# A change to a kernel

A Trainium2 kernel in raw Bass. Each change is traced through the code before it is run; then its result is given, and at the end why.

## The inputs

From the reference program:

~~~python
kernel_name = 'mk_metaformer_d2_conv_nhwc1024_r4_0cff22'
~~~

The reference program's inputs, by name, type and shape:

~~~text
x: float32 [4, 24, 16, 256]
L0_conv_W_qkv: float32 [256, 768]
L0_conv_W_proj: float32 [256, 256]
L0_conv_b_proj: float32 [256]
L0_ffn_gate_w: float32 [256, 8]
L0_ffn_gate_b: float32 [8]
L0_ffn_w1: float32 [8, 256, 1024]
L0_ffn_b1: float32 [8, 1024]
L0_ffn_w2: float32 [8, 1024, 256]
L0_ffn_b2: float32 [8, 256]
L1_conv_W_qkv: float32 [256, 768]
L1_conv_W_proj: float32 [256, 256]
L1_conv_b_proj: float32 [256]
L1_ffn_router_w: float32 [256, 8]
L1_ffn_W1: float32 [8, 256, 1344]
L1_ffn_b1: float32 [8, 1344]
L1_ffn_W2: float32 [8, 672, 256]
L1_ffn_b2: float32 [8, 256]
~~~

## The kernel

This version passes the check below. Parts that the changes do not touch are left out, as marked.

~~~python
from contextlib import ExitStack
import concourse.bass as bass
from concourse import mybir
F32 = mybir.dt.float32
F32R = mybir.dt.float32r
BF16 = mybir.dt.bfloat16
F16 = mybir.dt.float16
I32 = mybir.dt.int32
ALU = mybir.AluOpType
ACT = mybir.ActivationFunctionType
AX = mybir.AxisListType
P = 128
B, N, PIX, C = 4, 24, 16, 256
BN = B * N
TOKENS = B * N * PIX
TILES = TOKENS // P
KC = C // P
HEADS, HD = 16, 16
HPH = P // HD
GROUP = 4
HGROUPS = HEADS // GROUP
NPT = P // PIX
E, TOPK = 8, 2
PAIRS = TILES * TOPK
ACT_TILES = 8
MAX_BLOCKS = (TOKENS * TOPK + E * (P - 1)) // P
MIN_BLOCKS = TOKENS * TOPK // P
TABLE = MAX_BLOCKS + 3
TAB = MAX_BLOCKS + MAX_BLOCKS % 2
ROW_CHUNKS = 4
BUSY_LOAD, BUSY_TOP, BUSY_LIST, BUSY_GATHER, BUSY_LAYER, BUSY_LAST, BUSY_CHUNK = 18, 28, 16, 12, 4, 4, 5
XT_BANKS = (2, 3, 7, 0, 1, 4)
# ... lines 33 to 35 left out
SEED_ROWS = 4
V_BANKS = (6, 7, 4)
FOLD_MM, FOLD = 3, 7
# ... lines 39 to 44 stand in the diff
        self.kt = full + int(tail > 0)
        self.hidden = full * P + tail
        self.tiles = (slice(0, first_tiles), slice(first_tiles, self.kt))
        self.seed_wide = wide + (0 if tail else C)
FFN = [Ffn(wide=1024, full=8, tail=0, first_tiles=4, chunk=512), Ffn(wide=1344, full=5, tail=32, first_tiles=2, chunk=336)]
STACK_LOW, STACK_BIAS_LOW, STACK_ROWS = 64, 96, 98
WORDS = [KC * f.wide + f.kt * C for f in FFN]
SLOT_WORDS = max(WORDS)
SEED_WIDE = max(f.seed_wide for f in FFN)
LN_EPS = (1e-6, 1e-5)
class LayerSems:
    def __init__(self, sem, L):
# ... lines 57 to 59 left out
        self.std = sem(f"std_{L}")
        self.rstd = sem(f"rstd_{L}")
# ... lines 62 to 83 left out
        self.xn2 = sem(f"xn2_{L}")
        self.lg = sem(f"lg_{L}")
# ... lines 86 to 92 stand in the diff
        self.tab = sem(f"tab_{L}")
        self.seeded = sem(f"seeded_{L}")
# ... lines 95 to 121 left out
def metaformer(nc, x, conv_w, ffn_w, out):
    with ExitStack() as ctx:
        def sb(name, shape, dt=F32):
            return ctx.enter_context(nc.sbuf_tensor(name, shape, dt))
        def sem(name):
            return ctx.enter_context(nc.semaphore(name))
        banks = ctx.enter_context(nc.psum_tensor("banks", [P, 8, 512], F32))
        bank = [banks[:, i, :] for i in range(8)]
        w_hi = sb("w_hi", [P, SLOTS, SLOT_WORDS], F32R)
        w_lo = sb("w_lo", [P, SLOTS, SLOT_WORDS], F32R)
# ... lines 132 to 154 stand in the diff
        gated_bias = sb("gated_bias", [P, C])
        one_rows = sb("one_rows", [P, P])
        wroute = sb("wroute", [P, KC, E])
        broute = sb("broute", [P, E])
# ... lines 159 to 173 left out
        std = sb("std", [P, TILES])
        eps_col = sb("eps_col", [P, 2])
        rstd = sb("rstd", [P, TILES])
        less_mean = sb("less_mean", [P, TILES])
        xn2 = raw[:, 1, 0:TILES * C].rearrange("p (i c) -> p i c", i=TILES)
        logits = sb("logits", [P, TILES, E])
        all_ones = sb("all_ones", [P, P])
        b_col = sb("b_col", [P, KC])
# ... lines 182 to 210 stand in the diff
        tab_pieces = sb("tab_pieces", [1, TABLE], I32)
        tab_blocks = sb("tab_blocks", [1, 1], I32)
        id_sb = sb("id_sb", [P, 2, TAB])
        gather_tab = sb("gather_tab", [P, TABLE], I32)
        scatter_tab = sb("scatter_tab", [P, TABLE], I32)
        gate_tab = sb("gate_tab", [P, TABLE])
        xg = expert_io[:, 0:2 * C]
        y_rows = region_b[:, KC * TOKENS - PAIRS * P // 2:KC * TOKENS - PAIRS * P // 2 + 2 * C]
# ... lines 219 to 222 left out
        gcol = sb("gcol", [P, 1], I32)
        scol = sb("scol", [P, 4], I32)
# ... lines 225 to 227 left out
        other_batch = sb("other_batch", [B, GROUP, BN], BF16)
        after_or_at = sb("after_or_at", [P, P], BF16)
# ... lines 230 to 243 stand in the diff
        x_rows = x.rearrange("b n p c -> (b n p) c")
        out_rows = out.rearrange("b n p c -> (b n p) c")
# ... lines 246 to 255 left out
        x_part = sem("x_part")
        last_hot = sem("last_hot")
        stat = sem("stat")
        dve_chain = sem("dve_chain")
# ... lines 260 to 268 left out
        def wait_xn(eng, s, tiles):
            eng.wait_ge(s.xn, min(tiles, ACT_TILES))
            if tiles > ACT_TILES:
                eng.wait_ge(s.xn_dve, tiles - ACT_TILES)
# ... lines 273 to 277 left out
            return y_rows[:, half * C:(half + 1) * C]
        def y_sb(b):
# ... lines 280 to 289 stand in the diff
            with eng.Fori(begin, MIN_BLOCKS - end_less) as b:
                step(b)
            with eng.Fori(MIN_BLOCKS - end_less, MAX_BLOCKS - end_less) as b:
                with eng.If(b + end_less < blocks):
                    step(b)
                with eng.Else():
                    eng.nop()
        def block_loop(eng, step, lead, tab=None, gates=None):
# ... lines 298 to 302 left out
            if tab is not None:
                eng.wait_ge(tab, 3)
# ... lines 305 to 314 left out
        def for_pieces(eng, pieces, split):
            if pieces is None:
                return
            first, end = pieces
# ... lines 319 to 344 left out
        def _(sp):
            def load_x(L, src):
                v = src.rearrange("(i p) c -> p i c", p=P)
                s = lay[L]
                for done, a, b in zip(x_in, (0, 2, 4, 8), (2, 4, 8, TILES)):
                    sp.dma_start(xres[:, a:b, :], v[:, a:b, :]).then_inc(done, 16)
# ... lines 351 to 410 left out
            for L in range(2):
# ... lines 412 to 433 left out
                if L == 0:
                    load_conv(1)
                    sp.wait_ge(s.lg, 1)
# ... lines 437 to 443 left out
                if L == 0:
                    sp.wait_ge(s.w_lo, PIECES * E)
                    load_expert(1, 0, 0)
                    sp.wait_ge(s.tab, 2)
# ... lines 448 to 452 left out
            sp.wait_ge(lay[1].tab, 2)
# ... lines 454 to 456 left out
        def _(pool):
            cc = [0]
            def made(ins):
                cc[0] += 1
                ins.then_inc(made_seq, 1)
                pool.wait_ge(made_seq, cc[0])
# ... lines 463 to 471 left out
            made(pool.affine_select(out=in_batch[:, :], in_=in_batch[:, :], compare_op=ALU.is_ge, fill=0.0,
                                    base=0, pattern=[[1, BN]], channel_multiplier=-N))
            made(pool.affine_select(out=in_batch[:, :], in_=in_batch[:, :], compare_op=ALU.is_ge, fill=0.0,
                                    base=N - 1, pattern=[[-1, BN]], channel_multiplier=N))
            made(pool.memset(other_batch[:, :, :], 0.0))
            made(pool.affine_select(out=other_batch[:, :, :], in_=other_batch[:, :, :], compare_op=ALU.is_ge, fill=NEG,
                                    base=0, pattern=[[0, GROUP], [1, BN]], channel_multiplier=-N))
            made(pool.affine_select(out=other_batch[:, :, :], in_=other_batch[:, :, :], compare_op=ALU.is_ge, fill=NEG,
                                    base=N - 1, pattern=[[0, GROUP], [-1, BN]], channel_multiplier=N))
            pool.sem_inc(const_done, 1)
            made(pool.memset(after_or_at[:, :], -1.0))
            made(pool.affine_select(out=after_or_at[:, :], in_=after_or_at[:, :], compare_op=ALU.is_ge, fill=0.0,
                                    base=0, pattern=[[-1, P]], channel_multiplier=1))
# ... lines 485 to 502 stand in the diff
                w = WORDS[L] // PIECES
                for q in range(PIECES * SLOTS):
                    e, at = q // PIECES, slice((q % PIECES) * w, (q % PIECES + 1) * w)
                    pool.wait_ge(s.first_hi, q + 1)
                    if q == HELD_SPLIT:
                        pool.wait_ge(x_part, L + 1)
# ... lines 509 to 522 left out
                pool.wait_ge(s.tab, 1)
# ... lines 524 to 534 left out
                def scatter(b, rows, n):
# ... lines 536 to 541 left out
                    pool.indirect_dma_start(out=acc, out_offset=bass.IndirectOffsetOnAxis(ap=scol[:, n:n + 1], axis=0),
                                            in_=rows, in_offset=None, bounds_check=TOKENS - 1,
# ... lines 544 to 557 stand in the diff
                step(1, 1)
                with pool.Fori(2, MIN_BLOCKS - 2, 2) as b:
# ... lines 560 to 574 left out
        def _(act):
# ... lines 576 to 583 left out
            for L in range(2):
# ... lines 585 to 587 left out
                def deviations(g, second):
                    act.wait_ge(s.var, TILES * second + 4 * (g + 1))
                    nc.scalar.activation(std[:, 4 * g:4 * g + 4], mean_var[:, 4 * g:4 * g + 4, 1], ACT.Sqrt,
                                         bias=eps_col[:, second:second + 1]).then_inc(s.std, 1)
                def normalise(tiles):
                    act.wait_ge(s.rstd, tiles.start // 4 + 1)
                    for i in tiles:
                        nc.scalar.activation(xn[:, i, :], xres[:, i, :], ACT.Identity,
                                             bias=less_mean[:, i:i + 1], scale=rstd[:, i:i + 1]).then_inc(s.xn, 1)
# ... lines 597 to 661 left out
                for j in range(0, 8, 2):
# ... lines 663 to 666 left out
                                   bank[j % 4][0:BN, :].rearrange("p (h q d) -> p h q d", h=2, q=PIX)
                                   ).then_inc(s.o_act, 1)
# ... lines 669 to 675 stand in the diff
                    nc.scalar.copy(outT[:, j // 4, :, 4 * (j % 4):4 * (j % 4) + 4].rearrange("p n q -> p q n"),
# ... lines 677 to 679 left out
                for g in range(3):
                    deviations(g, 1)
                    if g == 2:
                        act.wait_ge(s.std, 6)
                        nc.scalar.activation(table_out[:, 2 * L + 1:2 * L + 2], std[:, 0:1], ACT.Exp)
                    act.wait_ge(s.rstd, 4 + g)
# ... lines 686 to 701 stand in the diff
                                   ).then_inc(s.bias_hot, 1)
# ... lines 703 to 710 left out
                def seed(b, e, pair):
                    chunks = slice(2 * pair, 2 * pair + 2)
                    act.wait_ge(seed_in, e + (E * L + 1))
                    if after(b, 1):
                        act.wait_ge((s.h, s.silu)[pair] if L else s.h, 2 * b)
# ... lines 716 to 773 left out
        def _(dve):
# ... lines 775 to 779 left out
            for L in range(2):
                s, f = lay[L], FFN[L]
                def chain(ins):
                    nchain[0] += 1
                    ins.then_inc(dve_chain, 1)
                    dve.wait_ge(dve_chain, nchain[0])
                def sums_of(tiles):
                    for i in tiles:
                        nc.vector.bn_stats(stats[:, i, :], xres[:, i, :]).then_inc(stat, 1)
                    nstat[0] += len(tiles)
                def stats_of(tiles):
                    dve.wait_ge(stat, nstat[0])
                    for i in tiles:
                        nc.vector.bn_aggr(mean_var[:, i, :], stats[:, i, :]).then_inc(s.var, 1)
                def reciprocals(g, second):
                    dve.wait_ge(s.std, 3 * second + g + 1)
                    tiles = slice(4 * g, 4 * g + 4)
                    chain(nc.vector.reciprocal(rstd[:, tiles], std[:, tiles]))
                    if 3 * second + g < 5:
                        less_means(g)
                def less_means(g):
                    tiles = slice(4 * g, 4 * g + 4)
                    nc.vector.scalar_tensor_tensor(out=less_mean[:, tiles], in0=mean_var[:, tiles, 0], scalar=-1.0,
                                                   in1=rstd[:, tiles], op0=ALU.mult, op1=ALU.mult).then_inc(s.rstd, 1)
# ... lines 804 to 856 left out
                for k in range(KC):
                    nc.vector.tensor_tensor(qmask[:, HPH * k:HPH * (k + 1), :],
                                            qk[:, 0, k, :].unsqueeze(1).to_broadcast([P, HPH, BN]),
                                            q_mask[:, :].unsqueeze(2).to_broadcast([P, HPH, BN]),
                                            ALU.mult).then_inc(s.qm, 1)
# ... lines 862 to 868 left out
                def sm_back(g):
                    dve.wait_ge(s.expd, g + 1)
                    chain(nc.vector.reciprocal(row_sum[:, heads(g)], row_sum[:, heads(g)]))
                    nc.vector.tensor_tensor(probs[:, heads(g), :], probs[:, heads(g), :],
                                            row_sum[:, heads(g)].unsqueeze(2).to_broadcast([BN, GROUP, BN]),
                                            ALU.mult).then_inc(s.attn, 1)
# ... lines 875 to 888 left out
                nc.vector.tensor_copy(b_logit[:, :], bank[5][:, KC * E:KC * E + E]).then_inc(fold, 1)
                dve.wait_ge(s.v, PIX)
                nc.vector.tensor_copy(v_logits[:, :, :], v_sb[:, :, C:C + E]).then_inc(fold, 1)
                for g in range(3):
                    tiles = slice(4 * g, 4 * g + 4)
                    nc.vector.tensor_tensor(xres[:, tiles, :], xres[:, tiles, :],
                                            bproj[:, :].unsqueeze(1).to_broadcast([P, 4, C]), ALU.add).then_inc(s.b_added, 1)
# ... lines 896 to 907 left out
                dve.wait_ge(s.std, 3)
# ... lines 909 to 911 left out
                def tiles_bc(a):
                    return a.unsqueeze(2).to_broadcast([P, TILES, E])
                def experts_bc(a):
# ... lines 915 to 1008 stand in the diff
                chain(nc.vector.tensor_reduce(blk_e[:, 0, :], blk_cmp[:, :, :], AX.X, ALU.add))
                chain(nc.vector.tensor_scalar(tab_e[:, :], blk_e[:, 0, :], float(E - 1), None, ALU.min))
                nc.vector.tensor_scalar(tab_blocks[:, :], endblk[0:1, E - 1:E], -float(MIN_BLOCKS), None, ALU.add
                                        ).then_inc(s.tab, 1)
                if L == 0:
                    dve.wait_ge(s.exp8, 2)
                    chain(nc.vector.tensor_reduce(small[:, 1, :], prob8[:, :, :], AX.X, ALU.add))
                else:
                    dve.wait_ge(s.exp8, 1)
                    chain(nc.vector.tensor_scalar(small[:, 1, :], small[:, 0, :], 1.0, None, ALU.add))
                chain(nc.vector.reciprocal(gate[:, 0, :], small[:, 1, :]))
                chain(nc.vector.tensor_tensor(gate[:, 1, :], small[:, 0, :], gate[:, 0, :], ALU.mult))
# ... lines 1021 to 1027 stand in the diff
                    dve.wait_ge(s.xT_hi, b + 1)
                    nc.vector.tensor_tensor(xT_lo[:, :, :], bank[7][:, 0:C].rearrange("p (k s) -> p k s", k=KC),
                                            xT_hi[:, :, :].bitcast(F32), ALU.subtract).then_inc(s.xT_lo, 1)
# ... lines 1031 to 1038 left out
                def gate_bias(b):
# ... lines 1040 to 1042 left out
                        dve.wait_ge(s.e_sb, b)
                    nc.vector.tensor_scalar(gated_bias[:, :], seed_row(L, e % SEED_ROWS)[:, f.wide:f.wide + C],
# ... lines 1045 to 1052 stand in the diff
                chain(nc.vector.tensor_scalar(due, tab_e[:, 3:TABLE], float(PIECES), float(PIECES * (SLOTS - 1)),
                                              ALU.mult, ALU.subtract))
                chain(nc.vector.tensor_tensor(due, due, free[:, 0:TABLE - 3], ALU.min))
                chain(nc.vector.tensor_tensor(tab_pieces[:, 0:TABLE - 3], due, done[:, 0:TABLE - 3], ALU.max))
                chain(nc.vector.tensor_scalar(id_sb[:, 1, :], id_sb[:, 0, :], -1.0, float(BIG_ROW), ALU.is_equal, ALU.mult))
                chain(nc.vector.tensor_tensor(scatter_tab[:, 0:TAB], id_sb[:, 0, :], id_sb[:, 1, :], ALU.add))
                def gates():
# ... lines 1060 to 1063 left out
                    nc.vector.tensor_tensor(gate_tab[:, 0:TAB], id_sb[:, 1, :], gatep[:, 2, :], ALU.add
                                            ).then_inc(s.tab, 1)
                    dve.wait_ge(s.tab, 3)
                def last_onehot(b, n):
                    nc.vector.scalar_tensor_tensor(out=last_rel[:, n, :], in0=tile_first[:, :], scalar=-1.0,
                                                   in1=col(id_sb[:, 0, :], b).to_broadcast([P, TILES]),
                                                   op0=ALU.mult, op1=ALU.add).then_inc(last_hot, 1)
                    dve.wait_ge(last_hot, 2 * n + 1)
                    nc.vector.tensor_tensor(last_hots[n], iota[:, :].unsqueeze(1).to_broadcast([P, TILES, P]),
                                            last_rel[:, n, :].unsqueeze(2).to_broadcast([P, TILES, P]),
                                            ALU.is_equal).then_inc(last_hot, 1)
# ... lines 1075 to 1136 left out
        def _(pe):
# ... lines 1138 to 1154 left out
            for L in range(2):
# ... lines 1156 to 1198 left out
                for v in range(2):
                    for m in range(KC):
                        for k in range(KC):
                            o = (KC * v + m) * BN
                            mm = pe.matmul(bank[5][:, o:o + BN], wqkv[:, k, v * C + m * P:v * C + (m + 1) * P],
# ... lines 1204 to 1213 left out
                for kd in range(KC):
                    for k in range(KC):
                        mm = pe.transpose(bank[5][:, (KC * kd + k) * P:(KC * kd + k + 1) * P],
                                          wproj[:, k, kd * P:(kd + 1) * P], ident[:, :])
                mm.then_inc(fold_mm, 1)
# ... lines 1219 to 1225 left out
                for k in range(KC):
                    mm = pe.matmul(bank[5][:, KC * E:KC * E + E], all_ones[:, :], b_route[:, k, :],
                                   start=(k == 0), stop=(k == KC - 1))
                mm.then_inc(fold_mm, 1)
# ... lines 1230 to 1236 left out
                for j in range(8):
# ... lines 1238 to 1240 left out
                    for h in (2 * j, 2 * j + 1):
                        o = (h - 2 * j) * C
                        mm = pe.matmul(bank[j % 4][0:BN, o:o + C], attnT[:, h, :], v_sb[:, :, h * HD:(h + 1) * HD],
                                       start=True, stop=True)
                    mm.then_inc(s.av_mm, 1)
                for j in range(8):
# ... lines 1247 to 1252 left out
                    for q in range(4):
                        mm = pe.transpose(bank[4 + j % 4][:, q * BN:(q + 1) * BN], o_sb[:, q0 + q, k * P:(k + 1) * P],
                                          ident[0:BN, 0:BN])
                    mm.then_inc(s.oT_mm, 1)
# ... lines 1257 to 1259 left out
                for j in range(6):
                    if j >= 4:
                        pe.wait_ge(s.attn, HGROUPS + j - 3)
                    for i in range(2):
                        n = NPT * (2 * j + i)
                        for k in range(KC):
                            mm = pe.matmul(bank[2 * (j % 4) + i][:, 0:C + E], outT[:, k, n:n + NPT, :], wproj[:, k, :],
                                           start=(k == 0), stop=(k == KC - 1))
# ... lines 1268 to 1286 stand in the diff
                    pe.matmul(bank[n][:, :], busy_in[:, :],
                              busy_in[:, :].unsqueeze(1).to_broadcast([P, 512 // P, P]), start=True, stop=True
                              ).then_inc(swept, 1)
                keep_busy(BUSY_GATHER, 7)
                pe.wait_ge(s.tab, 2)
                def x_transpose(b, half):
# ... lines 1293 to 1298 left out
                    for k in range(KC):
                        mm = pe.transpose(bank[7][:, k * P:(k + 1) * P], rows[:, k * P:(k + 1) * P], ident[:, :])
                    mm.then_inc(s.xT_mm, 1)
# ... lines 1302 to 1304 left out
                def first_product(b, e):
# ... lines 1306 to 1309 left out
                    for n, c in enumerate(order):
# ... lines 1311 to 1313 left out
                        for k in range(KC):
                            mm = product(bank[c][:, 0:f.chunk], xT_hi[:, k, :], xT_lo[:, k, :], high[:, k, cs],
                                         low[:, k, cs], False, k == KC - 1, onto=True)
                        mm.then_inc(s.h_mm, 1)
                def h_transpose(b):
                    for j in range(2):
# ... lines 1320 to 1322 left out
                        for k in range(f.tiles[j].start, f.tiles[j].stop):
# ... lines 1324 to 1328 left out
                            mm = pe.transpose(bank[4 + j][0:rows, o:o + P], tile, ident[:, :])
                        mm.then_inc(s.hT_mm, 1)
                def second_product(b, e):
# ... lines 1332 to 1335 left out
                    for k in range(f.full):
# ... lines 1337 to 1339 left out
                        mm = product(bank[6][:, 0:C], hT_hi[:, k, :], hT_lo[:, k, :], high[:, k, :], low[:, k, :],
                                     k == 0, k == f.kt - 1)
                    if f.tail:
                        mm = pe.matmul(bank[6][:, 0:C], hT_hi[0:STACK_ROWS, f.full, :], high[0:STACK_ROWS, f.full, :],
                                       start=False, stop=True)
                    mm.then_inc(s.e_mm, 1)
# ... lines 1346 to 1353 left out
                    first_product(b + 1, e_new)
                blocks = block_count(pe)
# ... lines 1356 to 1366 stand in the diff
                pe.wait_ge(s.tab, 3)
                step(1, 0)
# ... lines 1369 to 1377 left out
                def last_rows(j, n):
                    for i in range(2):
                        mm = pe.matmul(bank[XT_BANKS[j]][:, i * C:(i + 1) * C], last_hots[n][:, 2 * j + i, :], last_y[n],
# ... lines 1381 to 1424 left out
~~~

## The check

Each version is built for the chip and then run in the instruction-level simulator with its race detector on. The run must end, and the outputs must be finite and agree with the reference within bounds. A version can fail by a data race, a semaphore race, a deadlock, NaN or inf, wrong values, a read of memory that it has not written, or a refusal by the build. The simulator fills memory that was never written with NaN and refuses most reads of bytes that still belong to an earlier tile.

## Change 1, to the kernel above

~~~diff
--- before.py
+++ after.py
@@ -39,6 +39,8 @@
 PIECES = 4
 NEG = -1.0e30
 BIG_ROW = 4096
+GROUPS = PAIRS // 2
+TO_BLOCK = 1.5 * 2.0 ** 30
 class Ffn:
     def __init__(self, wide, full, tail, first_tiles, chunk):
         self.wide, self.full, self.tail, self.chunk, self.chunks = wide, full, tail, chunk, wide // chunk
@@ -86,7 +88,7 @@
         self.top2 = sem(f"top2_{L}")
         self.exp8 = sem(f"exp8_{L}")
         self.cnt_mm = sem(f"cnt_mm_{L}")
-        self.blk_hot = sem(f"blk_hot_{L}")
+        self.gates = sem(f"gates_{L}")
         self.hot_rows = sem(f"hot_rows_{L}")
         self.hot_blk = sem(f"hot_blk_{L}")
         self.tab_mm = sem(f"tab_mm_{L}")
@@ -132,23 +134,25 @@
         raw = sb("raw", [P, 2, SLOT_WORDS])
         with nc.sbuf_tensor("seed_rows", [P, SEED_ROWS * SEED_WIDE], F32) as seed_rows:
             pass
-        xres = sb("xres", [P, TILES, C])
-        region_d = sb("region_d", [P, SEED_ROWS * SEED_WIDE - TILES * C])
+        xres_all = sb("xres", [P, TILES, C + E])
+        region_d = sb("region_d", [P, SEED_ROWS * SEED_WIDE - TILES * (C + E)])
+        xres = xres_all[:, :, 0:C]
+        x_logits = xres_all[:, :, C:C + E]
         with nc.sbuf_tensor("region_a", [P, 4096], F32) as region_a:
             pass
-        with nc.sbuf_tensor("onehot_blk", [P, PAIRS, 5, TAB], BF16) as onehot_blk:
+        with nc.sbuf_tensor("onehot_blk", [P, GROUPS, 4, TAB, 2], BF16) as onehot_blk:
             pass
         hT_hi = sb("hT_hi", [P, 8, P], F32R)
         hT_lo = sb("hT_lo", [P, 8, P], F32R)
         xT_hi = sb("xT_hi", [P, KC, P], F32R)
         xT_lo = sb("xT_lo", [P, KC, P], F32R)
         h_sb = sb("h_sb", [P, 1024])
-        blk_hot = sb("blk_hot", [P, PAIRS, TAB], BF16)
+        blk_hot = sb("blk_hot", [P, GROUPS, TAB, 2], BF16)
         region_a_rest = sb("region_a_rest", [P, 4096 - 2 * 1024 - 2 * C - 1024 - PAIRS * TAB // 2])
         with nc.sbuf_tensor("region_b", [P, KC * TOKENS], F32) as region_b:
             pass
         expert_io = sb("expert_io", [P, KC * TOKENS - PAIRS * P // 2])
-        onehot_row = sb("onehot_row", [P, PAIRS, P], BF16)
+        onehot_row = sb("onehot_row", [P, GROUPS, P, 2], BF16)
         wqkv = sb("wqkv", [P, KC, 3 * C + E])
         wproj = sb("wproj", [P, KC, C + E])
         bproj = sb("bproj", [P, C])
@@ -182,29 +186,29 @@
         b_route = sb("b_route", [P, KC, E])
         b_logit = sb("b_logit", [P, E])
         wprojT = sb("wprojT", [P, KC, C])
-        x_logits = sb("x_logits", [P, TILES, E])
         v_logits = sb("v_logits", [BN, PIX, E])
         lg2 = sb("lg2", [P, TILES, E])
         prob8 = sb("prob8", [P, TILES, E])
         past_io = expert_io[:, 2 * C + FFN[1].chunk * 2:]
         cand = past_io[:, 0:TILES * E].rearrange("p (i e) -> p i e", i=TILES)
         m_top = sb("m_top", [P, TOPK, TILES])
-        i_top = sb("i_top", [P, TOPK, TILES])
-        pick = sb("pick", [P, TOPK, E, TILES])
-        picked = sb("picked", [P, E, TILES], BF16)
+        pick = sb("pick", [P, TOPK, TILES, E], BF16)
+        nth = sb("nth", [P, TILES, E])
         gate = sb("gate", [P, TOPK, TILES])
         gate_part = sb("gate_part", [P, 3, TOPK, TILES], BF16)
         small = sb("small", [P, 4, TILES])
         incl = sb("incl", [P, E, TILES])
         place = sb("place", [P, E, TILES])
-        term = past_io[:, TILES * E:3 * TILES * E].rearrange("p (k e i) -> p k e i", k=TOPK, e=E)
-        cnt_i = sb("cnt_i", [P, 2, E], I32)
-        nblk = sb("nblk", [P, E])
+        slot_of = sb("slot_of", [P, TILES, E])
+        term = past_io[:, TILES * E:3 * TILES * E].rearrange("p (k i e) -> p k i e", k=TOPK, e=E)
+        padded = sb("padded", [P, E])
+        slots_of = sb("slots_of", [P, 1 + E])
+        first_slot = sb("first_slot", [P, 1 + E])
         endblk = sb("endblk", [P, E])
-        base = sb("base", [P, E])
-        slot_f = sb("slot_f", [P, TOPK, TILES])
-        slot_i = sb("slot_i", [P, 3, TOPK, TILES], I32)
-        rowblk = sb("rowblk", [P, 2, PAIRS])
+        slot_f = sb("slot_f", [P, PAIRS])
+        blk_slot = sb("blk_slot", [P, PAIRS])
+        less_blk = sb("less_blk", [P, PAIRS], BF16)
+        less_row = sb("less_row", [P, PAIRS], BF16)
         blk_cmp = sb("blk_cmp", [1, TABLE, E])
         blk_e = sb("blk_e", [1, 4, TABLE])
         tab_e = sb("tab_e", [1, TABLE], I32)
@@ -230,14 +234,14 @@
         ones = sb("ones", [P, P], BF16)
         iota_i = sb("iota_i", [P, P], I32)
         iota = sb("iota", [P, P])
-        expert_m8 = sb("expert_m8", [P, E])
         token_i = sb("token_i", [P, TILES], I32)
-        token_id = sb("token_id", [P, TILES])
+        token_id = sb("token_id", [P, TOPK, TILES], F16)
         tile_first = sb("tile_first", [P, TILES])
-        iota_bf = sb("iota_bf", [P, P], BF16)
+        less_iota = sb("less_iota", [P, P, 2], BF16)
         scan_keep = sb("scan_keep", [P, E, TILES])
+        tie_keep = sb("tie_keep", [P, TILES, E])
         busy_in = sb("busy_in", [P, P], BF16)
-        token_blk = onehot_blk[:, :, 0, :].bitcast(F16)
+        token_blk = onehot_blk[:, :, 0, :, :].bitcast(F16)
         xn_dram = nc.dram_tensor("xn_dram", [TOKENS, C], F32).ap()
         x_logits_dram = nc.dram_tensor("x_logits_dram", [BN * PIX, E], F32).ap()
         mid_dram = nc.dram_tensor("mid_dram", [TOKENS, C], F32).ap()
@@ -280,10 +284,10 @@
             return y_rows[:, bass.ds((b % 2) * C, C)] if register(b) else y_rows[:, (b % 2) * C:(b % 2 + 1) * C]
         def col(tab, b):
             return tab[:, bass.ds(b, 1)] if register(b) else tab[:, b:b + 1]
-        def blk_value(eng, v, value):
-            return eng.tensor_tensor(onehot_blk[:, :, v, :].rearrange("p (k i) b -> p k i b", k=TOPK),
-                                     blk_hot[:, :, :].rearrange("p (k i) b -> p k i b", k=TOPK),
-                                     value.unsqueeze(3).to_broadcast([P, TOPK, TILES, TAB]), ALU.mult)
+        def of_pair(a, j):
+            return a[:, j // 2, :, j % 2]
+        def pairs_bc(a, n):
+            return a.rearrange("p (g r) -> p g r", r=2).unsqueeze(2).to_broadcast([P, a.shape[1] // 2, n, 2])
         def block_count(eng):
             return eng.value_load(tab_blocks[0:1, 0:1], min_val=0, max_val=MAX_BLOCKS - MIN_BLOCKS) + MIN_BLOCKS
         def steps(eng, begin, end_less, blocks, step):
@@ -485,18 +489,22 @@
             made(pool.memset(ones[:, :], 1.0))
             made(pool.iota(iota_i[:, :], pattern=[[1, P]], base=0, channel_multiplier=0))
             made(pool.tensor_copy(iota[:, :], iota_i[:, :]))
-            made(pool.tensor_scalar(expert_m8[:, :], iota[:, 0:E], float(E), None, ALU.subtract))
             made(pool.iota(token_i[:, :], pattern=[[P, TILES]], base=0, channel_multiplier=0))
             made(pool.tensor_copy(tile_first[:, :], token_i[:, :]))
             made(pool.iota(token_i[:, :], pattern=[[P, TILES]], base=1, channel_multiplier=1))
-            made(pool.tensor_copy(token_id[:, :], token_i[:, :]))
-            made(pool.tensor_copy(iota_bf[:, :], iota_i[:, :]))
+            for k in range(TOPK):
+                made(pool.tensor_copy(token_id[:, k, :], token_i[:, :]))
+            for r in range(2):
+                made(pool.tensor_scalar(less_iota[:, :, r], iota[:, :], -1.0, None, ALU.mult))
             if SLOT_WORDS > WORDS[0]:
                 made(pool.memset(raw[:, :, WORDS[0]:SLOT_WORDS], 0.0))
             made(pool.memset(gather_tab[:, TAB:TABLE], 0))
             made(pool.memset(one_rows[:, :], 1.0))
             made(pool.memset(scan_keep[:, :, :], 1.0))
             made(pool.memset(scan_keep[:, :, 0:1], 0.0))
+            made(pool.memset(tie_keep[:, :, :], 1.0))
+            made(pool.memset(tie_keep[:, :, 0:1], 0.0))
+            made(pool.memset(slots_of[:, 0:1], 0.0))
             pool.sem_inc(const_done, 1)
             for L in range(2):
                 s = lay[L]
@@ -544,14 +552,11 @@
                                             oob_is_err=False, compute_op=ALU.add).then_inc(s.added, 16)
                 gather(0, 0)
                 gather(1, 1)
-                pool.wait_ge(s.blk_hot, 2)
-                for v in range(2):
-                    blk_value(nc.gpsimd, 2 + v, gate_part[:, v, :, :]).then_inc(s.hot_blk, 1)
-                    pool.wait_ge(s.hot_blk, v + 2)
                 def step(b, half=0):
                     gather(b + 2, half)
                     if after(b, 1):
                         scatter(b - 1, y_half(1 - half), 1 - half)
+                pool.wait_ge(s.tab, 2)
                 blocks = block_count(pool)
                 step(0)
                 pool.wait_ge(s.tab, 3)
@@ -669,7 +674,7 @@
                     if j < 4:
                         first_high(8 + L + j // 2, 9 + L + j // 2)
                 act.wait_ge(scores_dma, 16 * (2 * L + 1))
-                act.dma_start(x_logits[:, :, :], x_logits_dram.rearrange("(i p) e -> p i e", p=P)
+                act.dma_start(x_logits, x_logits_dram.rearrange("(i p) e -> p i e", p=P)
                               ).then_inc(scores_dma, 16)
                 for j in range(0, 8, 2):
                     act.wait_ge(s.oT_mm, j + 1)
@@ -686,16 +691,10 @@
                     for i in range(4 * g, 4 * g + 4):
                         nc.scalar.activation(xn2[:, i, :], xres[:, i, :], ACT.Identity,
                                              bias=less_mean[:, i:i + 1], scale=rstd[:, i:i + 1]).then_inc(s.xn2, 1)
-                act.wait_ge(s.top2, 1)
+                act.wait_ge(s.top2, 2)
                 if L == 0:
                     nc.scalar.activation(prob8[:, :, :], prob8[:, :, :], ACT.Exp).then_inc(s.exp8, 1)
                 nc.scalar.activation(small[:, 0, :], small[:, 0, :], ACT.Exp).then_inc(s.exp8, 1)
-                act.wait_ge(s.blk_hot, 1)
-                for i in range(TILES):
-                    pairs = slice(i, PAIRS, TILES)
-                    token = nc.scalar.activation(token_blk[:, pairs, :], blk_hot[:, pairs, :], ACT.Identity,
-                                                 scale=token_id[:, i:i + 1])
-                token.then_inc(s.hot_blk, 1)
                 act.wait_ge(s.tab, 2)
                 if f.tail:
                     nc.scalar.copy(bank[5][STACK_BIAS_LOW:P, 3 * P:4 * P], one_rows[STACK_BIAS_LOW:P, :]
@@ -915,94 +914,103 @@
                     return a.unsqueeze(1).to_broadcast([P, TILES, E])
                 dve.wait_ge(scores_dma, 32 * (L + 1))
                 dve.wait_ge(fold, FOLD * (L + 1))
-                chain(nc.vector.tensor_tensor(x_logits[:, :, :], x_logits[:, :, :], tiles_bc(std[:, :]), ALU.mult))
-                nc.vector.tensor_tensor(x_logits[:, :, :], x_logits[:, :, :], experts_bc(b_logit[:, :]), ALU.add
-                                        ).then_inc(x_part, 1)
+                chain(nc.vector.tensor_tensor(x_logits, x_logits, tiles_bc(std[:, :]), ALU.mult))
+                nc.vector.tensor_tensor(x_logits, x_logits, experts_bc(b_logit[:, :]), ALU.add).then_inc(x_part, 1)
                 dve.wait_ge(x_part, L + 1)
                 def add_projected(j):
                     dve.wait_ge(s.y_mm, j + 1)
                     pair = slice(2 * (j % 4), 2 * (j % 4) + 2)
                     tiles = slice(2 * j, 2 * j + 2)
-                    nc.vector.tensor_tensor(xres[:, tiles, :], xres[:, tiles, :], banks[:, pair, 0:C], ALU.add)
-                    nc.vector.tensor_tensor(logits[:, tiles, :], x_logits[:, tiles, :], banks[:, pair, C:C + E], ALU.add
+                    nc.vector.tensor_tensor(xres_all[:, tiles, :], xres_all[:, tiles, :], banks[:, pair, 0:C + E], ALU.add
                                             ).then_inc(s.attn, 1)
+                def top_two(cur):
+                    for k in range(TOPK):
+                        chain(nc.vector.tensor_reduce(m_top[:, k, :], cur, AX.X, ALU.max))
+                        chain(nc.vector.tensor_tensor(cand[:, :, :], cur, tiles_bc(m_top[:, k, :]), ALU.is_equal))
+                        chain(nc.vector.tensor_tensor_scan(nth[:, :, :].rearrange("p i e -> p (i e)"),
+                                                           tie_keep[:, :, :].rearrange("p i e -> p (i e)"),
+                                                           cand[:, :, :].rearrange("p i e -> p (i e)"),
+                                                           0.0, ALU.mult, ALU.add))
+                        first = nc.vector.scalar_tensor_tensor(out=pick[:, k, :, :], in0=nth[:, :, :], scalar=1.0,
+                                                               in1=cand[:, :, :], op0=ALU.is_equal, op1=ALU.mult)
+                        if k == 0:
+                            chain(first)
+                            chain(nc.vector.scalar_tensor_tensor(out=lg2[:, :, :], in0=pick[:, 0, :, :], scalar=NEG,
+                                                                 in1=cur, op0=ALU.mult, op1=ALU.add))
+                            cur = lg2[:, :, :]
+                    first.then_inc(s.top2, 1)
                 for j in range(6):
                     add_projected(j)
                     dve.wait_ge(s.attn, HGROUPS + j + 1)
+                    if L == 1 and j == 5:
+                        break
                     sums_of(range(2 * j, 2 * j + 2))
                     if j % 2 == 1:
                         stats_of(range(2 * j - 2, 2 * j + 2))
                     if j in (2, 4):
                         reciprocals(j // 2 - 1, 1)
-                reciprocals(2, 1)
-                dve.wait_ge(s.rstd, 5)
-                raw_logits = nc.vector.tensor_tensor(logits[:, :, :], logits[:, :, :], tiles_bc(rstd[:, :]), ALU.mult)
                 if L == 0:
+                    reciprocals(2, 1)
+                    dve.wait_ge(s.rstd, 5)
                     dve.wait_ge(const_done, 2)
-                    chain(raw_logits)
-                    raw_logits = nc.vector.tensor_tensor(logits[:, :, :], logits[:, :, :], experts_bc(broute[:, :]), ALU.add)
-                raw_logits.then_inc(s.lg, 1)
-                less_means(2)
-                dve.wait_ge(s.lg, 1)
-                cur = logits
-                for k in range(TOPK):
-                    chain(nc.vector.tensor_reduce(m_top[:, k, :], cur[:, :, :], AX.X, ALU.max))
-                    chain(nc.vector.tensor_tensor(cand[:, :, :], cur[:, :, :], tiles_bc(m_top[:, k, :]), ALU.is_equal))
-                    chain(nc.vector.tensor_tensor(cand[:, :, :], cand[:, :, :], experts_bc(expert_m8[:, :]), ALU.mult))
-                    chain(nc.vector.tensor_reduce(i_top[:, k, :], cand[:, :, :], AX.X, ALU.min))
-                    chain(nc.vector.tensor_tensor(pick[:, k, :, :].rearrange("p e i -> p i e"),
-                                                  experts_bc(expert_m8[:, :]), tiles_bc(i_top[:, k, :]), ALU.is_equal))
-                    if k == 0:
-                        chain(nc.vector.scalar_tensor_tensor(out=lg2[:, :, :],
-                                                             in0=pick[:, 0, :, :].rearrange("p e i -> p i e"),
-                                                             scalar=NEG, in1=logits[:, :, :],
-                                                             op0=ALU.mult, op1=ALU.add))
-                        cur = lg2
-                if L == 0:
+                    chain(nc.vector.tensor_tensor(logits[:, :, :], x_logits, tiles_bc(rstd[:, :]), ALU.mult))
+                    nc.vector.tensor_tensor(logits[:, :, :], logits[:, :, :], experts_bc(broute[:, :]), ALU.add
+                                            ).then_inc(s.lg, 1)
+                    less_means(2)
+                    dve.wait_ge(s.lg, 1)
+                    top_two(logits[:, :, :])
                     chain(nc.vector.tensor_tensor(prob8[:, :, :], logits[:, :, :], tiles_bc(m_top[:, 0, :]),
                                                   ALU.subtract))
-                nc.vector.tensor_tensor(small[:, 0, :], m_top[:, 1, :], m_top[:, 0, :], ALU.subtract).then_inc(s.top2, 1)
-                nc.vector.tensor_tensor(picked[:, :, :], pick[:, 0, :, :], pick[:, 1, :, :], ALU.add
-                                        ).then_inc(s.top2, 1)
+                    nc.vector.tensor_tensor(small[:, 0, :], m_top[:, 1, :], m_top[:, 0, :], ALU.subtract).then_inc(s.top2, 1)
+                else:
+                    top_two(x_logits)
+                    sums_of(range(10, 12))
+                    stats_of(range(8, 12))
+                    chain(nc.vector.tensor_tensor(small[:, 0, :], m_top[:, 1, :], m_top[:, 0, :], ALU.subtract))
                 dve.wait_ge(s.cnt_mm, 2)
                 from_here = bank[4][:, 0:E * TILES].rearrange("p (e i) -> p e i", e=E)
                 total = bank[4][:, E * TILES:2 * E * TILES].rearrange("p (e i) -> p e i", e=E)
                 flat = "p e i -> p (e i)"
                 chain(nc.vector.tensor_tensor_scan(incl[:, :, :].rearrange(flat), scan_keep[:, :, :].rearrange(flat),
                                                    total.rearrange(flat), 0.0, ALU.mult, ALU.add))
+                chain(nc.vector.tensor_scalar(padded[:, :], incl[:, :, TILES - 1], float(P) / 2 - 0.5, TO_BLOCK, ALU.add, ALU.add))
+                chain(nc.vector.tensor_scalar(slots_of[:, 1:1 + E], padded[:, :], TO_BLOCK, float(P), ALU.subtract, ALU.max))
                 chain(nc.vector.tensor_tensor(place[:, :, :], incl[:, :, :], from_here, ALU.add))
-                chain(nc.vector.tensor_scalar(cnt_i[:, 0, :], incl[:, :, TILES - 1], float(P - 1), None, ALU.add))
-                chain(nc.vector.tensor_scalar(cnt_i[:, 1, :], cnt_i[:, 0, :], 7, None, ALU.arith_shift_right))
-                chain(nc.vector.tensor_scalar(nblk[:, :], cnt_i[:, 1, :], 1.0, None, ALU.max))
-                chain(nc.vector.tensor_tensor_scan(endblk[:, :], scan_keep[:, 0, 1:1 + E], nblk[:, :], 0.0, ALU.mult, ALU.add))
-                chain(nc.vector.tensor_tensor(base[:, :], endblk[:, :], nblk[:, :], ALU.subtract))
-                chain(nc.vector.scalar_tensor_tensor(out=place[:, :, :], in0=base[:, :].unsqueeze(2)
-                                                     .to_broadcast([P, E, TILES]), scalar=float(P),
-                                                     in1=place[:, :, :], op0=ALU.mult, op1=ALU.add))
-                chain(nc.vector.tensor_tensor(term[:, :, :, :], place[:, :, :].unsqueeze(1)
-                                              .to_broadcast([P, TOPK, E, TILES]), pick[:, :, :, :], ALU.mult))
-                chain(nc.vector.tensor_reduce(slot_f[:, :, :], term[:, :, :, :].rearrange("p k e i -> p k i e"),
+                chain(nc.vector.tensor_tensor_scan(first_slot[:, :], scan_keep[:, 0, 1:2 + E], slots_of[:, :], 0.0,
+                                                   ALU.mult, ALU.add))
+                chain(nc.vector.tensor_tensor(slot_of[:, :, :].rearrange("p i e -> p e i"), place[:, :, :],
+                                              first_slot[:, 0:E].unsqueeze(2).to_broadcast([P, E, TILES]), ALU.add))
+                chain(nc.vector.tensor_tensor(term[:, :, :, :], slot_of[:, :, :].unsqueeze(1)
+                                              .to_broadcast([P, TOPK, TILES, E]), pick[:, :, :, :], ALU.mult))
+                chain(nc.vector.tensor_reduce(slot_f[:, :].rearrange("p (k i) -> p k i", k=TOPK), term[:, :, :, :],
                                               AX.X, ALU.add))
-                chain(nc.vector.tensor_copy(slot_i[:, 0, :, :], slot_f[:, :, :]))
-                chain(nc.vector.tensor_scalar(slot_i[:, 1, :, :], slot_i[:, 0, :, :], P - 1, None, ALU.bitwise_and))
-                chain(nc.vector.tensor_scalar(slot_i[:, 2, :, :], slot_i[:, 0, :, :], 7, None, ALU.arith_shift_right))
-                chain(nc.vector.tensor_copy(rowblk[:, :, :], slot_i[:, 1:3, :, :].rearrange("p v k i -> p v (k i)")))
-                nc.vector.tensor_tensor(blk_hot[:, :, :],
-                                        iota[:, 0:TAB].unsqueeze(1).to_broadcast([P, PAIRS, TAB]),
-                                        rowblk[:, 1, :].unsqueeze(2).to_broadcast([P, PAIRS, TAB]),
-                                        ALU.is_equal).then_inc(s.blk_hot, 1)
+                chain(nc.vector.tensor_scalar(blk_slot[:, :], slot_f[:, :], 0.5 - float(P) / 2, TO_BLOCK, ALU.add, ALU.add))
+                chain(nc.vector.tensor_scalar(less_blk[:, :], blk_slot[:, :], TO_BLOCK, -1.0 / P, ALU.subtract, ALU.mult))
+                chain(nc.vector.tensor_tensor(blk_hot[:, :, :, :], less_iota[:, 0:TAB, :].unsqueeze(1)
+                                              .to_broadcast([P, GROUPS, TAB, 2]), pairs_bc(less_blk[:, :], TAB), ALU.is_equal))
+                chain(nc.vector.scalar_tensor_tensor(out=less_row[:, :], in0=blk_slot[:, :], scalar=TO_BLOCK, in1=slot_f[:, :],
+                                                     op0=ALU.subtract, op1=ALU.subtract))
+                nc.vector.tensor_tensor(token_blk, blk_hot[:, :, :, :],
+                                        pairs_bc(token_id[:, :, :].rearrange("p k i -> p (k i)"), TAB), ALU.mult
+                                        ).then_inc(s.hot_blk, 1)
                 dve.wait_ge(s.y_mm, 6)
-                step_rows = PAIRS // ROW_CHUNKS
+                step_groups = GROUPS // ROW_CHUNKS
                 for c in range(ROW_CHUNKS):
-                    pairs = slice(c * step_rows, (c + 1) * step_rows)
-                    nc.vector.tensor_tensor(onehot_row[:, pairs, :],
-                                            iota[:, :].unsqueeze(1).to_broadcast([P, step_rows, P]),
-                                            rowblk[:, 0, pairs].unsqueeze(2).to_broadcast([P, step_rows, P]),
+                    groups = slice(c * step_groups, (c + 1) * step_groups)
+                    nc.vector.tensor_tensor(onehot_row[:, groups, :, :],
+                                            less_iota[:, :, :].unsqueeze(1).to_broadcast([P, step_groups, P, 2]),
+                                            pairs_bc(less_row[:, 2 * groups.start:2 * groups.stop], P),
                                             ALU.is_equal).then_inc(s.hot_rows, 1)
+                if L == 1:
+                    reciprocals(2, 1)
+                    dve.wait_ge(dve_chain, nchain[0])
+                    less_means(2)
+                    nc.vector.tensor_tensor(small[:, 0, :], small[:, 0, :], rstd[:, :], ALU.mult).then_inc(s.top2, 1)
                 dve.wait_ge(s.tab_mm, 1)
                 nc.vector.tensor_scalar(gather_tab[:, 0:TAB], bank[5][:, 0:TAB], -1.0, 0.0, ALU.add, ALU.max
                                         ).then_inc(s.tab, 1)
                 nc.vector.tensor_scalar(id_sb[:, 0, :], bank[5][:, 0:TAB], -1.0, None, ALU.add)
+                chain(nc.vector.tensor_scalar(endblk[:, :], first_slot[:, 1:1 + E], 1.0 / P, None, ALU.mult))
                 by_block = iota[0:1, 0:TABLE].unsqueeze(2).to_broadcast([1, TABLE, E])
                 chain(nc.vector.tensor_tensor(blk_cmp[:, :, :], by_block,
                                               endblk[0:1, :].unsqueeze(1).to_broadcast([1, TABLE, E]), ALU.is_ge))
@@ -1021,7 +1029,7 @@
                 for v in range(2):
                     chain(nc.vector.tensor_copy(gate_part[:, v, :, :], gate[:, :, :]))
                     chain(nc.vector.tensor_tensor(gate[:, :, :], gate[:, :, :], gate_part[:, v, :, :], ALU.subtract))
-                nc.vector.tensor_copy(gate_part[:, 2, :, :], gate[:, :, :]).then_inc(s.blk_hot, 1)
+                nc.vector.tensor_copy(gate_part[:, 2, :, :], gate[:, :, :]).then_inc(s.gates, 1)
                 dve.wait_ge(s.pool_split, PIECES * SLOTS)
                 dve.sem_inc(s.w_lo, PIECES * SLOTS)
                 def xT_low(b):
@@ -1045,8 +1053,11 @@
                                             col(gate_tab, b), None, ALU.mult).then_inc(s.gated, 1)
                     dve.wait_ge(s.gated, b + 1)
                 xT_low(0)
-                dve.wait_ge(s.blk_hot, 2)
-                blk_value(nc.vector, 4, gate_part[:, 2, :, :]).then_inc(s.hot_rows, 1)
+                dve.wait_ge(s.gates, 1)
+                for v in range(3):
+                    nc.vector.tensor_tensor(onehot_blk[:, :, 1 + v, :, :], blk_hot[:, :, :, :],
+                                            pairs_bc(gate_part[:, v, :, :].rearrange("p k i -> p (k i)"), TAB), ALU.mult
+                                            ).then_inc(s.hot_blk, 1)
                 done, due, free = blk_e[:, 1, :], blk_e[:, 2, 0:TABLE - 3], blk_e[:, 3, :]
                 chain(nc.vector.tensor_scalar(free, tab_e[:, :], float(PIECES), float(PIECES * (E - SLOTS)), ALU.mult, ALU.min))
                 chain(nc.vector.tensor_tensor_scan(done, ones[0:1, 0:TABLE], free, 0.0, ALU.add, ALU.min))
@@ -1268,19 +1279,20 @@
                     mm.then_inc(s.y_mm, 1)
                 pe.wait_ge(s.attn, HGROUPS + 4)
                 keep_busy(BUSY_TOP, 7)
-                pe.wait_ge(s.top2, 2)
+                pe.wait_ge(s.top2, 1)
                 if L == 0:
                     pe.wait_ge(const_done, 2)
                 for n, m in ((0, after_or_at), (1, ones)):
-                    pe.matmul(bank[4][:, n * E * TILES:(n + 1) * E * TILES], m[:, :],
-                              picked[:, :, :].rearrange("p e i -> p (e i)"), start=True, stop=True
-                              ).then_inc(s.cnt_mm, 1)
+                    for k in range(TOPK):
+                        mm = pe.matmul(bank[4][:, n * E * TILES:(n + 1) * E * TILES], m[:, :],
+                                       pick[:, k, :, :].rearrange("p i e -> p e i"), start=(k == 0), stop=(k == TOPK - 1))
+                    mm.then_inc(s.cnt_mm, 1)
                 keep_busy(BUSY_LIST, 0)
                 pe.wait_ge(s.hot_blk, 1)
                 for j in range(PAIRS):
                     if j % (PAIRS // ROW_CHUNKS) == 0:
                         pe.wait_ge(s.hot_rows, j // (PAIRS // ROW_CHUNKS) + 1)
-                    mm = pe.matmul(bank[5][:, 0:TAB], onehot_row[:, j, :], token_blk[:, j, :],
+                    mm = pe.matmul(bank[5][:, 0:TAB], of_pair(onehot_row, j), of_pair(token_blk, j),
                                    start=(j == 0), stop=(j == PAIRS - 1))
                 mm.then_inc(s.tab_mm, 1)
                 for n in range(4):
@@ -1356,11 +1368,9 @@
                 e_old, e_last = expert_of(blocks - 2), expert_of(blocks - 1)
                 x_transpose(0, 0)
                 first_product(0, expert_of(0))
-                pe.wait_ge(s.hot_blk, 3)
-                pe.wait_ge(s.hot_rows, ROW_CHUNKS + 1)
+                pe.wait_ge(s.hot_blk, 4)
                 for j in range(PAIRS):
-                    mm = pe.matmul(bank[6][:, 0:3 * TAB], onehot_row[:, j, :],
-                                   onehot_blk[:, j, 2:5, :].rearrange("p v b -> p (v b)"),
+                    mm = pe.matmul(bank[6][:, 0:3 * TAB], of_pair(onehot_row, j), onehot_blk[:, j // 2, 1:4, :, j % 2],
                                    start=(j == 0), stop=(j == PAIRS - 1))
                 mm.then_inc(s.tab_mm, 1)
                 step(0, 1)
~~~

### Trace

1. The hunks, in diff order.
- Constants: adds `GROUPS` = 12 and `TO_BLOCK` = 1.5·2^30.
- Semaphores: `blk_hot_L` becomes `gates_L`.
- SBUF: `xres_all` [P,12,264] holds `xres` and `x_logits`, and `region_d` shrinks. `onehot_blk`, `blk_hot` and `onehot_row` become [group, ..., 2].
- Small buffers: `i_top`, `picked`, `cnt_i`, `nblk`, `base`, `slot_i`, `rowblk`, `expert_m8`, `iota_bf` go. `nth`, `slot_of`, `padded`, `slots_of`, `first_slot`, `blk_slot`, `less_blk`, `less_row`, `tie_keep`, `less_iota` come. `token_id` becomes F16.
- Helpers: `of_pair` and `pairs_bc` replace `blk_value`.
- Pool: new constants; the gate one-hots go and `wait_ge(s.tab, 2)` is added.
- ACT: the `x_logits` DMA target changes, `top2` is awaited at 2, and the token one-hots go.
- DVE: fused add, new top-2, new slot arithmetic, one-hots, and in layer 1 a late `rstd`.
- PE: counts from `pick` (bank 4), tables in banks 5 and 6, `hot_blk` awaited at 1 and 4.

2. Sizes. TILES=12, PAIRS=24, MAX_BLOCKS=4088//128=31, TABLE=34, TAB=32. `SEED_WIDE`=1344, so the seed area is 5376 words; `xres_all` takes 3168 and `region_d` 2208, sum 5376. `onehot_blk` is 12·4·32·2·2 = 6144 bytes, inside `hT_hi`+`hT_lo` (8192). `blk_hot` stays 1536 bytes and `onehot_row` stays 6144. Small buffers: about 1696 bytes out and 1704 in, so growth is about 8 bytes before padding. The full total cannot be formed.

3. Does rounding through `TO_BLOCK` give ceil and floor? In [2^30, 2^31) the fp32 spacing is 128. Count 0 gives 63.5→0, then max with 128 gives 128. Count 1 gives 64.5→128; count 128 gives 191.5→128; count 129 gives 192.5→256. For slots: slot 0 gives −63.5→0, 127 gives 63.5→0, 128 gives 64.5→128. No ties exist because of the half. The Trainium skill states fp32 compute on VectorE, and both intermediate sums are exact before the rounding add. Correct.

4. First slots: `slots_of[:,0]`=0 comes from Pool; the scan over `scan_keep[:, 0, 1:2 + E]` reads nine ones (indices 1..9 of 12). So `first_slot[0]`=0 and `first_slot[8]`=128·blocks. `endblk` = `first_slot[:, 1:]`/128 is the old `endblk`, chained before `blk_cmp`. Counts are exact in fp32.

5. Places. `after_or_at` holds −1 for p≥j, so its product is minus the count at or after the token in the tile. Added to the inclusive tile sum, that gives the zero-based place. `slot_of` is written through "p i e -> p e i" and read as [i,e] with `pick` [k,i,e]. The reduce over e gives `slot_f` in (k i) order. `less_blk` = −block, and `less_row` = 128·block − slot = −row; both are at most 127 in size, so exact in bf16. `less_iota` holds −n twice, so the equalities hold. Negative zero against zero also compares equal.

6. Top-2. `tie_keep[:, :, 0:1]`=0 resets the scan per tile, and `(nth == 1) * cand` picks the first maximum only. The k=0 pick is chained and masks `lg2` by NEG. The last pick is not chained: could `term` read it stale? It increments `top2`, PE waits on `top2` at 1, and DVE waits `s.cnt_mm` at 2 before `term`. Closed.

7. PE counts. For each of two maps, k=0 starts and k=1 accumulates into 96 columns of bank 4. The second map's start clears the bank's bits, not data, and the first map is already finished, so no sum is lost. The moving operand "p i e -> p e i" gives columns (e,i), matching `from_here`.

8. One-hot shapes. `pairs_bc` gives [P,12,32,2] with steps 2,0,1: three free dims, within the 3-D patterns named for this instruction by the Trainium skill's page on DVE scalar operands. Row chunks: three groups each, `less_row` slices 0:6, 6:12, 12:18, 18:24; PE waits at j=0,6,12,18. Pair 0 reads group 0 parity 0, pair 13 group 6 parity 1, pair 23 group 11 parity 1. `token_id` up to 1536 is exact in F16. The 3-D moving operand [3,32] for 96 output columns has the same form as the `v_sb` matmul. Legal in shape.

9. Who writes constants before use? `less_iota`, `token_id`, `tie_keep`, `slots_of` all precede Pool's second `sem_inc(const_done, 1)`, and DVE waits `const_done` at 2 before `top_two` in layer 0. Closed.

10. Semaphores. `hot_blk`: token 1, gate pieces 2, 3, 4; PE waits 1 then 4. `hot_rows`: 4. `top2` in layer 0: pick, then `small` after the chained `prob8`. In layer 1: pick, then scaled `small`. ACT waits 2 in both. `lg` is no longer raised in layer 1, and the printed SP wait is under `if L == 0`. Hidden waits cannot be judged.

11. Can layer 1 deadlock? The break at j=5 follows the `attn` wait. `var` reaches 20 at j=3 and 24 after `stats_of(range(8, 12))`. ACT's third deviation needs 24 and raises `std` to 6. DVE then runs `reciprocals(2, 1)`, and `less_means(2)` raises `rstd` to 6, freeing ACT's `xn2`. Scaled `small` raises `top2` to 2, ACT exps it, and DVE waits `exp8` only later. No cycle. The gap times positive `rstd` equals the old logit gap, and ranking does not change.

12. `x_logits` now lies under the seed rows. Is every cell read before a seed load? In layer 0 it is read before `less_means(2)`; in layer 1 `top_two` precedes it. Thus the last four `xn2` tiles come after every read. The seed load's wait is left out; if it covers all `xn2`, the order holds. For the inbound DMA in layer 1, the scores are computed from newly loaded `xres`, which already had to follow old seed use. DVE writes to `xres` during that DMA touch columns 0:256, not 256:264. Chunks of `xres` still fall on the same seed rows (tiles 4–7: words 1056..2112, rows 0 and 1).

13. `onehot_blk` over `hT`: the layer-1 DVE write follows `cnt_mm`, issued after PE's layer-0 products. PE completes the gate table before `step(0, 1)`, hence before new `hT`. `cand` and `term` end at word 1184+288=1472 of 1536 and are written after `y_mm` 6; `onehot_row` too. Pool's `value_load` is covered by `tab` at 2. `gate_part` is read after `gates`.

14. No printed line yields a fault. The riskiest access is the strided `x_logits` inside the seed area; it is closed on the read side by the DVE reads preceding `less_means(2)` and so the final `xn2`. Its residual risk is the unseen seed wait. The forecast is a pass.

Verdict before the run: it passes the check (chance of passing: 80 in 100).

### Result

The version passed the check. It also gave the right result on a Trainium2 chip.

## Why change 1 passed

A near version read memory that it had not written, or went out of bounds:

~~~text
RuntimeError: Attempt to read data for sbuf tensor tab_blocks (id: 71) accessed memory that's uninitialized
~~~

From that version to this one:

~~~diff
--- before.py
+++ after.py
@@ -557,4 +557,5 @@
                     if after(b, 1):
                         scatter(b - 1, y_half(1 - half), 1 - half)
+                pool.wait_ge(s.tab, 2)
                 blocks = block_count(pool)
                 step(0)
~~~

The removed Pool block contained `pool.wait_ge(s.blk_hot, 2)`. DVE raised that count at `gate_part[:, 2, :, :]`, after writing `tab_blocks`, so the wait also protected Pool's `value_load` in `block_count(pool)`. With the block gone, the earlier printed `pool.wait_ge(s.tab, 1)` proves that `gather_tab` is written, but nothing of later DVE writes. `tab_blocks` is written by a later DVE instruction, whose `.then_inc(s.tab, 1)` brings the count to 2. The added `pool.wait_ge(s.tab, 2)` therefore orders that write before the load.

The near version differs only by this line, and its message names `tab_blocks` as uninitialized. The message does not name the reader, but the added line delays only Pool, directly before the load in `block_count(pool)`, and with it the error is gone, so the reader is Pool's load. The deciding rule comes from the code and the message: a semaphore count raised by a DVE instruction covers its write and DVE's earlier writes, not a later one. The Trainium skill's overview page says the engines run in parallel and synchronize only through semaphores, so without the wait the read is unordered on a chip too. Harm there is likely, but no chip run of the near version is shown. The present version gave the right result on a chip.

The rest holds as well: 128-spaced fp32 rounding reproduces ceil and floor, and `pick` reaches `term` through `cnt_mm`.

The trace in hindsight. The forecast was right. The step that closes the real risk is step 13: "Pool's `value_load` is covered by `tab` at 2". It is correct, but it is one clause and does not link the new wait to the removed `blk_hot` wait. Step 14 ranked `x_logits` in the seed area as riskiest, while the near version failed at `tab_blocks`. Recounted: 3168 + 2208 = 5376 words, 1184 + 288 = 1472 of 1536, growth of 8 bytes, `var` at 20 then 24. Step 12 rested on the left-out wait before the seed load, and step 10 left hidden waits open. The pass settles both doubts for this program, as well as the total space that step 2 could not form.

To carry over. When a change removes a block with a semaphore wait, list the later reads and writes on that engine which the wait also covered, and check that a remaining or added wait covers the access that each must follow.
